# A change to a kernel

A Trainium2 kernel in Tile. Each change is traced through the code before it is run; then its result is given, and at the end why.

## The reference

~~~python
import numpy as np
import jax
import jax.numpy as jnp
def _softmax(x, axis=-1):
    return jax.nn.softmax(x, axis=axis)
def _gelu(x):
    return jax.nn.gelu(x, approximate=True)
def _silu(x):
    return jax.nn.silu(x)
def _sigmoid(x):
    return jax.nn.sigmoid(x)
def _layernorm(x, axis=-1, eps=1e-5):
    m = jnp.mean(x, axis=axis, keepdims=True)
    v = jnp.var(x, axis=axis, keepdims=True)
    return (x - m) / jnp.sqrt(v + eps)
def _scatter_add(tgt, idx, src, axis=0):
    return tgt.at[idx].add(src)
def _segment_sum(src, seg, n):
    return jax.ops.segment_sum(src, seg, n)
kernel_name = 'mk_gnn_resnorm_d1_gnn_768_125b85'
def setup_inputs(seed: int = 0):
    np.random.seed(seed)
    _w = jnp.asarray
    def _rec_inputs():
        import jax
        import jax.numpy as jnp
        _gk = jax.random.key(seed)
        x = -0.000364 + 1 * jax.random.normal(jax.random.fold_in(_gk, 1), (10000, 768), jnp.float32)
        _s = jax.random.randint(jax.random.fold_in(_gk, 2), (80000,), 0, 10000, jnp.int32)
        _d = jax.random.randint(jax.random.fold_in(_gk, 3), (80000,), 0, 10000, jnp.int32)
        _loop = jnp.arange(10000, dtype=jnp.int32)
        src = jnp.concatenate([_s, _d, _loop])
        dst = jnp.concatenate([_d, _s, _loop])
        _o = jnp.argsort(dst, stable=True)
        src = src[_o]
        dst = dst[_o]
        return x, src, dst
    x, src, dst = _rec_inputs()
    def _L0_gnn_setup():
        import jax, jax.numpy as jnp
        import numpy as np
        N_NODES = 20000
        N_EDGES = 160000
        IN_DIM = 768
        HID = 256
        HEADS = 4
        OUT_DIM = 768
        LN_EPS = 1e-05
        def _add_self_loops(edge_index, n):
            loop = jnp.arange(n, dtype=edge_index.dtype)
            return jnp.concatenate([edge_index, jnp.stack([loop, loop])], axis=1)
        def gat_conv(x, edge_index, W, a_src, a_dst, bias, heads, out_ch, concat):
            n = x.shape[0]
            ei = _add_self_loops(edge_index, n)
            src, dst = (ei[0], ei[1])
            xl = (x @ W).reshape(n, heads, out_ch)
            alpha_src = jnp.einsum('nhc,hc->nh', xl, a_src)
            alpha_dst = jnp.einsum('nhc,hc->nh', xl, a_dst)
            e = jax.nn.leaky_relu(alpha_src[src] + alpha_dst[dst], 0.2)
            m = jax.ops.segment_max(e, dst, num_segments=n)
            e = jnp.exp(e - m[dst])
            s = jax.ops.segment_sum(e, dst, num_segments=n)
            alpha = e / (s[dst] + 1e-16)
            msg = xl[src] * alpha[:, :, None]
            out = jax.ops.segment_sum(msg, dst, num_segments=n)
            out = out.reshape(n, heads * out_ch) if concat else out.mean(axis=1)
            return out + bias
        def layer_norm(x, g, b):
            mu = jnp.mean(x, axis=-1, keepdims=True)
            var = jnp.var(x, axis=-1, keepdims=True)
            return (x - mu) * jax.lax.rsqrt(var + LN_EPS) * g + b
        key = jax.random.key(seed)
        ks = jax.random.split(key, 16)
        s = 0.02
        HC = HID * HEADS
        return {'x': jax.random.normal(ks[0], (N_NODES, IN_DIM), jnp.float32), 'edge_index': jax.random.randint(ks[1], (2, N_EDGES), 0, N_NODES, jnp.int64 if jax.config.jax_enable_x64 else jnp.int32), 'W1': jax.random.normal(ks[2], (IN_DIM, HC), jnp.float32) * s, 'a_src1': jax.random.normal(ks[3], (HEADS, HID), jnp.float32) * s, 'a_dst1': jax.random.normal(ks[4], (HEADS, HID), jnp.float32) * s, 'b1': jnp.zeros((HC,), jnp.float32), 'g1': jnp.ones((HC,), jnp.float32), 'be1': jnp.zeros((HC,), jnp.float32), 'Wr1': jax.random.normal(ks[5], (IN_DIM, HC), jnp.float32) * s, 'br1': jnp.zeros((HC,), jnp.float32), 'W2': jax.random.normal(ks[6], (HC, OUT_DIM), jnp.float32) * s, 'a_src2': jax.random.normal(ks[7], (1, OUT_DIM), jnp.float32) * s, 'a_dst2': jax.random.normal(ks[8], (1, OUT_DIM), jnp.float32) * s, 'b2': jnp.zeros((OUT_DIM,), jnp.float32), 'g2': jnp.ones((OUT_DIM,), jnp.float32), 'be2': jnp.zeros((OUT_DIM,), jnp.float32), 'Wr2': jax.random.normal(ks[9], (HC, OUT_DIM), jnp.float32) * s, 'br2': jnp.zeros((OUT_DIM,), jnp.float32)}
    _L0_gnn_all = _L0_gnn_setup()
    _L0_gnn_in = {k: v for k, v in _L0_gnn_all.items() if k in ('W1', 'a_src1', 'a_dst1', 'b1', 'g1', 'be1', 'Wr1', 'br1', 'W2', 'a_src2', 'a_dst2', 'b2', 'g2', 'be2', 'Wr2', 'br2', )}
    del _L0_gnn_all
    return {
        "x": x,
        "src": src,
        "dst": dst,
        "L0_gnn_W1": _L0_gnn_in["W1"],
        "L0_gnn_a_src1": _L0_gnn_in["a_src1"],
        "L0_gnn_a_dst1": _L0_gnn_in["a_dst1"],
        "L0_gnn_b1": _L0_gnn_in["b1"],
        "L0_gnn_g1": _L0_gnn_in["g1"],
        "L0_gnn_be1": _L0_gnn_in["be1"],
        "L0_gnn_Wr1": _L0_gnn_in["Wr1"],
        "L0_gnn_br1": _L0_gnn_in["br1"],
        "L0_gnn_W2": _L0_gnn_in["W2"],
        "L0_gnn_a_src2": _L0_gnn_in["a_src2"],
        "L0_gnn_a_dst2": _L0_gnn_in["a_dst2"],
        "L0_gnn_b2": _L0_gnn_in["b2"],
        "L0_gnn_g2": _L0_gnn_in["g2"],
        "L0_gnn_be2": _L0_gnn_in["be2"],
        "L0_gnn_Wr2": _L0_gnn_in["Wr2"],
        "L0_gnn_br2": _L0_gnn_in["br2"],
    }
def reference(x, src, dst, L0_gnn_W1, L0_gnn_a_src1, L0_gnn_a_dst1, L0_gnn_b1, L0_gnn_g1, L0_gnn_be1, L0_gnn_Wr1, L0_gnn_br1, L0_gnn_W2, L0_gnn_a_src2, L0_gnn_a_dst2, L0_gnn_b2, L0_gnn_g2, L0_gnn_be2, L0_gnn_Wr2, L0_gnn_br2):
    import jax
    import jax.numpy as jnp
    def _L0_gnn_ref(x, edge_index, W1, a_src1, a_dst1, b1, g1, be1, Wr1, br1, W2, a_src2, a_dst2, b2, g2, be2, Wr2, br2):
        import jax, jax.numpy as jnp
        import numpy as np
        N_NODES = 20000
        N_EDGES = 160000
        IN_DIM = 768
        HID = 256
        HEADS = 4
        OUT_DIM = 768
        LN_EPS = 1e-05
        def _add_self_loops(edge_index, n):
            loop = jnp.arange(n, dtype=edge_index.dtype)
            return jnp.concatenate([edge_index, jnp.stack([loop, loop])], axis=1)
        def gat_conv(x, edge_index, W, a_src, a_dst, bias, heads, out_ch, concat):
            n = x.shape[0]
            ei = _add_self_loops(edge_index, n)
            src, dst = (ei[0], ei[1])
            xl = (x @ W).reshape(n, heads, out_ch)
            alpha_src = jnp.einsum('nhc,hc->nh', xl, a_src)
            alpha_dst = jnp.einsum('nhc,hc->nh', xl, a_dst)
            e = jax.nn.leaky_relu(alpha_src[src] + alpha_dst[dst], 0.2)
            m = jax.ops.segment_max(e, dst, num_segments=n)
            e = jnp.exp(e - m[dst])
            s = jax.ops.segment_sum(e, dst, num_segments=n)
            alpha = e / (s[dst] + 1e-16)
            msg = xl[src] * alpha[:, :, None]
            out = jax.ops.segment_sum(msg, dst, num_segments=n)
            out = out.reshape(n, heads * out_ch) if concat else out.mean(axis=1)
            return out + bias
        def layer_norm(x, g, b):
            mu = jnp.mean(x, axis=-1, keepdims=True)
            var = jnp.var(x, axis=-1, keepdims=True)
            return (x - mu) * jax.lax.rsqrt(var + LN_EPS) * g + b
        h0 = x
        h = gat_conv(x, edge_index, W1, a_src1, a_dst1, b1, HEADS, HID, True)
        h = layer_norm(h, g1, be1)
        h = jax.nn.relu(h)
        h = h + (h0 @ Wr1 + br1)
        h1 = h
        h = gat_conv(h, edge_index, W2, a_src2, a_dst2, b2, 1, OUT_DIM, False)
        h = layer_norm(h, g2, be2)
        h = h + (h1 @ Wr2 + br2)
        return h
    edge_index = jnp.stack([src, dst])
    x = _layernorm(x + _L0_gnn_ref(x, edge_index, L0_gnn_W1, L0_gnn_a_src1, L0_gnn_a_dst1, L0_gnn_b1, L0_gnn_g1, L0_gnn_be1, L0_gnn_Wr1, L0_gnn_br1, L0_gnn_W2, L0_gnn_a_src2, L0_gnn_a_dst2, L0_gnn_b2, L0_gnn_g2, L0_gnn_be2, L0_gnn_Wr2, L0_gnn_br2), axis=-1)
    return x
~~~

## The kernel

This version passes the check below. Parts that the changes do not touch are left out, as marked.

~~~python
import itertools
import math
from contextlib import ExitStack, contextmanager
import concourse.bass as bass
import concourse.tile as tile
from concourse import mybir
from concourse._compat import with_exitstack
from concourse.bass import ds
from concourse.masks import make_identity
F32 = mybir.dt.float32
I32 = mybir.dt.int32
BF16 = mybir.dt.bfloat16
# ... lines 13 to 15 left out
P = 128
# ... lines 17 to 24 left out
LISTS = 4
G = 4
# ... lines 27 to 38 left out
def slot_counts(n_nodes, n_edges):
    rate = max(n_edges / n_nodes - 1.0, 0.1)
    tails, term, below = [], math.exp(-rate), 0.0
    for k in range(DEGREES):
        below += term
        tails.append(max(n_nodes * (1.0 - below), 0.0))
        term *= rate / (k + 1)
    counts = []
    for t in range(-(-n_nodes // P)):
# ... lines 48 to 50 left out
        counts.append(min(k + 1, DEGREES - 2))
    return counts
@with_exitstack
def gnn_kernel(ctx, tc, x, x_cols, src, dst, src_col, dst_col, W1, a_src1, a_dst1, b1, g1, be1, Wr1, br1,
               W2, a_src2, a_dst2, b2, g2, be2, Wr2, br2, out, n_edges):
    nc = tc.nc
    N, D0 = out.shape
    H1, DH1 = a_src1.shape
    H2, DH2 = a_src2.shape
    C1, C2 = H1 * DH1, H2 * DH2
    R1, R2 = C1 + 2 * H1 + 1, C2 + 2 * H2
    NT = -(-N // P)
    NP = NT * P
    NCH = src_col.shape[1]
    NA = dst.shape[0] // (P * P)
    CAPS = slot_counts(N, n_edges)
    SLOTS = CAPS
    TURNS = list(range(NT - 1, -1, -2))
    TURNS += sorted(set(range(NT)) - set(TURNS))
    FIRST, TOTAL = [0] * NT, 0
    for t in TURNS:
        FIRST[t], TOTAL = TOTAL, TOTAL + SLOTS[t]
    PSUM = bass.MemoryType.PSUM
    K0, K1 = D0 // P, C1 // P
    dram = ctx.enter_context(tc.tile_pool(name="dram", bufs=1, space=bass.MemoryType.DRAM))
    table1 = dram.tile([NP + 1, R1], F32, name="table1")
    table2 = dram.tile([NP + 1, R2], F32, name="table2")
    res2 = dram.tile([NP, C2], F32, name="res2")
    h1_d = dram.tile([NT, P, C1], F32, name="h1_d")
    x_d = dram.tile([NT, P, D0], F32, name="x_d")
    shift = dram.tile([1, C2], F32, name="shift")
# ... lines 82 to 85 left out
    def psum_for_products():
        nonlocal ps_big, ps_tr
        with tc.tile_pool(name="ps_big", bufs=2, space=PSUM) as ps_big, \
                tc.tile_pool(name="ps_tr", bufs=2, space=PSUM) as ps_tr:
            yield
# ... lines 91 to 103 left out
    def spread(pool, v, name, queue=None):
        n = v.shape[-1] if len(v.shape) == 1 else v.shape[0] * v.shape[1]
        b = pool.tile([P, n], F32, name=name)
        (queue or nc.scalar).dma_start(b, bass.AP(tensor=v.tensor, offset=v.offset, ap=[[0, P], [1, n]]))
        return b
    def weights(pool, w, name, more=0):
        k, n = w.shape
# ... lines 111 to 113 left out
    def transposed(pool, a, n, name):
        k = n // P
        aT = pool.tile([P, k, P], F32, name=name)
        for j in range(0, k, BANK // P):
# ... lines 118 to 121 left out
            nc.scalar.copy(aT[:, j:j + m, :], p[:, :m, :])
        return aT
    def product(aT, w, n, pool=None):
        k = w.shape[1]
# ... lines 126 to 144 left out
    def prepare():
        with tc.tile_pool(name="prep", bufs=1, side="right") as pool, \
                tc.tile_pool(name="prep2", bufs=2, side="right") as pool2:
            rows = pool.tile([P, NA, P], I32, name="rows")
            nc.sync.dma_start(rows, bass.AP(tensor=dst.tensor, offset=0, ap=[[P, P], [P * P, NA], [1, P]]))
            nxt = pool.tile([P, NA, P], I32, name="nxt")
            nc.sync.dma_start(nxt, bass.AP(tensor=dst.tensor, offset=1, ap=[[P, P], [P * P, NA], [1, P]]))
# ... lines 152 to 155 left out
            yield
            yield
# ... lines 158 to 164 left out
            yield
# ... lines 166 to 169 left out
            NB = NT + 1
# ... lines 171 to 174 left out
            rest = pool.tile([P, NB], F32, name="rest")
            at = pool.tile([P, NB], I32, name="at")
            W, STEP = 8, 3
            yield
            def remainder(j, m, chunk):
# ... lines 180 to 182 left out
                nc.vector.reduce_sum(rest[:, j:j + m], below[:, :m], axis=AX.X)
            asked = []
            for j in range(0, NB, STEP):
# ... lines 186 to 192 left out
                for i in range(m):
                    nc.gpsimd.indirect_dma_start(
                        out=chunk[:, i, :], out_offset=None, in_=dst.rearrange("(c e) o -> c (e o)", e=P),
                        in_offset=bass.IndirectOffsetOnAxis(ap=at[:, j + i:j + i + 1], axis=0))
# ... lines 197 to 199 left out
                yield
# ... lines 201 to 203 left out
            nc.vector.scalar_tensor_tensor(first, whole, float(P), rest, op0=OP.mult, op1=OP.add)
# ... lines 205 to 208 left out
            assert NT < 256
# ... lines 210 to 218 left out
            before = pool.tile([P, NT + 1, D], BF16, name="before")
            nc.vector.memset(before[:, 0, :], 0.0)
            for j in range(NT):
                nc.vector.tensor_add(before[:, j + 1, :], before[:, j, :], hot[:, j, :])
                if j % 32 == 31:
                    yield
            ones = pool.tile([P, P], BF16, name="ones")
            nc.vector.memset(ones, 1.0)
# ... lines 227 to 235 left out
            yield
            yield
            p = ps_tr.tile([P, BANK // P, P], F32, name="tr")
            nc.tensor.matmul(p[:, 0, :D], ones, before[:, NT, :], start=True, stop=True)
# ... lines 240 to 253 left out
            def write(upto):
                nonlocal written
                for j in range(written, min(written + SCATTERS, upto)):
                    nc.gpsimd.indirect_dma_start(
                        out=order_d[j % LISTS][:, :],
                        out_offset=bass.IndirectOffsetOnAxis(ap=to[:, j:j + 1], axis=0),
# ... lines 260 to 262 left out
            for j in range(0, NT, W):
# ... lines 264 to 266 left out
                nc.tensor.matmul(p[:, :m * D], ones, before[:, j:j + m, :], start=False, stop=True)
# ... lines 268 to 273 left out
                if j // W % 2:
                    write(known)
                    known = j + m
                    yield
            while written < NT:
                write(NT)
                yield
            yield
            sorted_ = pool.tile([P, NT, 4], I32, name="sorted_")
            others = [pool.tile([P, NT, 4], I32, name=n) for n in ("rows", "nxt", "info")]
            with nc.allow_non_contiguous_dma(reason="16 bytes a node"):
                for to, d in zip([sorted_] + others, order_d):
                    nc.sync.dma_start(to, d.rearrange("(t p) f -> p t f", p=P))
                    yield
                nc.vector.tensor_scalar(less_rank, rank, -1.0, None, op0=OP.mult)
                nc.sync.dma_start(table1[:NP, R1 - 1:].rearrange("(p j) r -> p (j r)", p=P), less_rank)
                yield
# ... lines 291 to 302 left out
            def listed(t, window):
                m, k = window.shape[1:]
                v = [P, m, k]
                shape = [P, LISTS, CAPS[0]]
                have, got, eq = (pool2.tile(shape, F32, name=n, bufs=1)[:, :m, :k] for n in ("have", "got", "eq"))
# ... lines 308 to 319 left out
                for i in range(m):
                    c, d = FIRST[t + i], FIRST[t + i] + SLOTS[t + i]
# ... lines 322 to 324 left out
            for t in range(0, NT, LISTS):
                m, k = min(LISTS, NT - t), max(CAPS[t], 2)
                window = pool2.tile([P, LISTS, CAPS[0]], I32, name="window", bufs=3)[:, :m, :k]
                for i in range(m):
                    nc.gpsimd.indirect_dma_start(
                        out=window[:, i, :], out_offset=None, in_=src,
                        in_offset=bass.IndirectOffsetOnAxis(ap=begin[:, t + i:t + i + 1], axis=0))
# ... lines 332 to 334 left out
                yield
            yield
# ... lines 337 to 351 left out
            yield
            p = ps_tr.tile([P, BANK // P, P], F32, name="tr")
            nc.tensor.transpose(p[:, 0, :], worst.to_broadcast([P, P]), ident)
            nc.vector.reduce_max(wrong[:, 0:1], p[:, 0, :], axis=AX.X)
            nc.vector.tensor_scalar(fits, wrong[0:1, 0:1], 0.0, None, op0=OP.is_le)
    def gather(to, table, index, **more):
        nc.gpsimd.indirect_dma_start(out=to, out_offset=None, in_=table,
                                     in_offset=bass.IndirectOffsetOnAxis(ap=index, axis=0), **more)
    def divided(small, h_, acc, total, bias, heads, dh):
        inv = small.tile([P, heads], F32, name="inv")
        nc.vector.tensor_scalar(inv, total, 1e-16, None, op0=OP.add)
        nc.vector.reciprocal(inv, inv)
        for h in range(heads):
            s = slice(h * dh, (h + 1) * dh)
            if bias is None:
                nc.vector.tensor_scalar(h_[:, s], acc[:, s], inv[:, h:h + 1], None, op0=OP.mult)
            else:
                nc.vector.scalar_tensor_tensor(h_[:, s], acc[:, s], inv[:, h:h + 1], bias[:, s],
                                               op0=OP.mult, op1=OP.add)
    class Ring:
        def __init__(self, table, size, own, views, at=None):
            self.table, self.size, self.own, self.issued = table, size, own, 0
            self.at = at or list(range(TOTAL))
            self.views = views
# ... lines 376 to 382 stand in the diff
                    gather(self.slot(q), self.table[:, :], slots[:, q:q + 1], bounds_check=NP - 1,
                           oob_is_err=False)
                self.issued = q + 1
        def place(self, q):
            r = q % self.size
            for v in self.views:
                if r < v.shape[1]:
                    return v, r
                r -= v.shape[1]
        def slot(self, q):
            v, r = self.place(q)
            return v[:, r, :]
        def parts(self, lo, hi):
            while lo < hi:
                v, r = self.place(lo)
                m = min(hi - lo, v.shape[1] - r)
                yield lo, lo + m, v[:, r:r + m, :]
                lo += m
    def logits(small, ring, lo, hi, ad, heads, c, top=None):
        n = hi - lo
        e = small.tile([P, ring.size, heads], F32, name="e")[:, :n]
        for a, b, rows in ring.parts(lo, hi):
            nc.vector.tensor_tensor(e[:, a - lo:b - lo], rows[:, :, c + heads:c + 2 * heads],
                                    ad[:, None, :].to_broadcast([P, b - a, heads]), op=OP.add)
# ... lines 407 to 413 left out
        for a, b, rows in ring.parts(lo, hi):
            if not ring.own:
# ... lines 416 to 418 left out
    def normalised(small, e, heads, t):
# ... lines 420 to 424 left out
        nc.vector.tensor_mul(e, e, total[:, None, :].to_broadcast([P, e.shape[1], heads]))
    def doubled(e, t):
        nc.vector.tensor_scalar(e[:, 0], e[:, 0], loops[:, TURNS[t]:TURNS[t] + 1], None, op0=OP.mult)
    def multiply(row, e, dh):
        for h in range(e.shape[1]):
            s = slice(h * dh, (h + 1) * dh)
            nc.scalar.activation(row[:, s], row[:, s], AF.Copy, scale=e[:, h:h + 1])
    def weigh(acc, row, e, dh, first=None, shared=False):
        if shared:
            c = e.shape[1] * dh
            nc.vector.tensor_add(acc[:, :c], acc[:, :c], row[:, :c])
            return
        for h in range(e.shape[1]):
            s = slice(h * dh, (h + 1) * dh)
            nc.vector.scalar_tensor_tensor(acc[:, s], row[:, s], e[:, h:h + 1],
                                           (acc if first is None else first)[:, s], op0=OP.mult, op1=OP.add)
    def pieces(a, width):
        return [a[:, c:c + width] for c in range(0, a.shape[1], width)]
# ... lines 443 to 452 left out
    def scaled(to, parts, mean_and_deviation, g, b):
        mean, inv = mean_and_deviation
        c = 0
        for a in parts:
            d = c + a.shape[1]
# ... lines 458 to 460 left out
    def load(s, w):
        nc.sync.dma_start(s[:, :, :w.shape[1]], w.rearrange("(k p) n -> p k n", p=P))
# ... lines 463 to 467 left out
    w2, wr1 = (wp.tile([P, k, n], F32, name=s) for s, k, n in (("w2", K1, R2), ("wr1", K0, C1)))
    with tc.tile_pool(name="w1", bufs=1) as w1p, tc.tile_pool(name="l1", bufs=2) as io, \
            psum_for_products(), tc.manual_schedule():
        w1 = w1p.tile([P, K0, C1], F32, name="w1")
# ... lines 472 to 480 left out
        as_b, ad_b = spread(w1p, a_src1, "as1_b"), spread(w1p, a_dst1, "ad1_b")
        none = w1p.tile([P, R1], F32, name="none")[:1]
        nc.vector.memset(none[:, :C1], 0.0)
        nc.vector.memset(none[:, C1:], -BIG)
        nc.scalar.dma_start(table1[NP:NP + 1, :], none)
        nc.scalar.dma_start(table2[NP:NP + 1, :], none[:, C1 - C2:C1 + 2 * H2])
        b1_b = w1p.tile([P, R1], F32, name="none")[:, :C1]
        nc.scalar.dma_start(b1_b, bass.AP(tensor=b1.tensor, offset=b1.offset, ap=[[0, P], [1, C1]]))
        def weight_steps():
            with nc.allow_non_contiguous_dma(reason="1024 numbers"):
                nc.scalar.dma_start(br1_c, br1.rearrange("(k p) -> p k", p=P))
            yield
            yield
            brT = spread_br1(w1p, "brT")
            load(w2, W2)
            for i, a in enumerate((a_dst2, a_src2)):
                vec = spread(w1p, a, "a2")
                for k in range(K1):
                    yield
                    m = io.tile([P, C1], F32, name="scr")[:, :C2]
                    nc.vector.tensor_mul(m, w2[:, k, :C2], vec)
                    nc.scalar.activation(m, m, AF.Copy, accum_out=w2[:, k, C2 + i:C2 + i + 1])
            load(wr1, Wr1)
            yield
            q = product(brT, w2, R2)
            row = io.tile([P, R1], F32, name="row")
            nc.scalar.copy(row[:, :R2], q[:, :R2])
            nc.vector.tensor_add(lift, row[:, C2:C2 + 1], row[:, C2 + 1:R2])
            nc.scalar.dma_start(shift, row[0:1, :C2])
        steps = itertools.zip_longest(prepare(), weight_steps())
        for t in range(NT):
            p = product(xTs.pop(t), w1, C1)
            row = io.tile([P, R1], F32, name="row")
            nc.scalar.copy(row[:, :C1], p[:, :C1])
            for i, vec in enumerate((ad_b, as_b)):
                m = io.tile([P, C1], F32, name="scr")
                nc.vector.tensor_mul(m, p[:, :C1], vec)
                for h in range(H1):
                    s = slice(h * DH1, (h + 1) * DH1)
                    nc.scalar.activation(m[:, s], m[:, s], AF.Copy,
                                         accum_out=row[:, C1 + i * H1 + h:C1 + i * H1 + h + 1])
            nc.gpsimd.tensor_add(row[:, :C1], row[:, :C1], b1_b)
            load_x(t + 2)
            nc.sync.dma_start(table1[t * P:(t + 1) * P, :R1 - 1], row[:, :R1 - 1])
            next(steps, None)
        for _ in steps:
            pass
    SLOTS, FIRST = [SLOTS[t] for t in TURNS], [FIRST[t] for t in TURNS]
    SLOTS1, FIRST1 = SLOTS, FIRST
    turns = sorted(range(NT), key=lambda t: SLOTS[t] + 2 * (t >= NT - 2))
    turns.insert(-3, turns.pop())
    def begin_layer2(mem):
        rest = mem.shape[1]
        def at_end(n):
# ... lines 535 to 553 stand in the diff
        nc.scalar.add_instruction(mybir.InstLoadActFuncSet(name=nc.get_next_instruction_name(), act_func_set_id=6, engine=nc.scalar.engine))
        with tc.tile_pool(name="b1", bufs=1) as pool, tc.tile_pool(name="small1", bufs=2) as small, \
                tc.tile_pool(name="ps_acc1", bufs=1, space=PSUM) as ps_acc, \
                tc.tile_pool(name="ps_h1", bufs=2, space=PSUM) as ps_half, \
                tc.tile_pool(name="ps_r1", bufs=1, space=PSUM) as ps_r, tc.manual_schedule():
            ring = Ring(table1, RING1, {}, [mem.rearrange("p (k n) -> p k n", n=R1)])
            def fetch_x(t):
                xt = pool.tile([P, D0], F32, name="xt")
                gather(xt, x[:, :], nodes(t))
                nc.sync.dma_start(x_d[t], xt)
                return xt
            def halves(to, a):
                moves, per = [], BANK // P
                for j in range(0, to.shape[1], per):
                    m = min(per, to.shape[1] - j)
                    p = ps_half.tile([P, BANK], F32, name="half").rearrange("p (k n) -> p k n", n=P)
                    for i in range(m):
                        nc.tensor.transpose(p[:, i, :], a[:, (j + i) * P:(j + i + 1) * P], ident)
                    moves.append(lambda j=j, m=m, p=p: nc.scalar.copy(to[:, j:j + m, :], p[:, :m, :]))
                return moves
            def from_x(t):
                xT = pool.tile([P, K0, P], F32, name="xT")
                return xT, halves(xT, xt)
            xt = fetch_x(0)
            ring.fetch(SLOTS[0])
            g1_b, be1_b = (spread(pool, v, n) for v, n in ((g1, "g1"), (be1, "be1")))
            accs = [ps_acc.tile([P, 2 * BANK], F32, name=f"acc{i}") for i in range(2)]
            def on_pe(t):
                return min(max(SLOTS[t] // 2 - 5, 1), ON_PE1, SLOTS[t])
            def later_on_pe(t):
                return min(max((SLOTS[t] - 20) // 2, 1), ON_PE1)
            def summed(acc, diagonals, e, q, lo, hi, m):
# ... lines 586 to 589 left out
                for k in range(lo, hi):
                    for i in range(H1):
                        c, d = i * DH1, (i + 1) * DH1
                        nc.tensor.matmul(acc[:, c:d], diagonals[:, k * H1 + i, :], ring.slot(q + k)[:, c:d],
                                         start=(k == 0 and c % BANK == 0),
                                         stop=(k == m - 1 and (d % BANK == 0 or d == C1)),
                                         skip_group_check=True)
            def weights_of(t):
                n, m, at = SLOTS[t], on_pe(t), FIRST[t]
                cuts = cuts_of(t)
                ad = ring.slot(at)[:, C1:C1 + H1]
                if len(cuts) > 2:
                    own = ad
                    ad = small.tile([P, H1], F32, name="ad")
                    nc.vector.tensor_copy(ad, own)
                e, top = logits(small, ring, at, at + cuts[1], ad, H1, C1)
                yield {0: (e, None)}
# ... lines 607 to 614 left out
                for lo, hi in ((0, min(m, 2)), (min(m, 2), m)):
                    summed(acc, diagonals, e, at, lo, hi, m)
                    yield acc
                for lo, hi in zip(cuts[1:], cuts[2:]):
                    e, new = logits(small, ring, at + lo, at + hi, ad, H1, C1, top)
# ... lines 620 to 622 left out
                    yield
# ... lines 624 to 632 left out
                        nc.vector.tensor_mul(e, e, total[:, None, :].to_broadcast([P, hi - lo, H1]))
                    sums, m = accs[(t + 1) % 2], later_on_pe(t)
                    diagonals = pool.tile([P, ON_PE1 * H1, P], F32, name="diagonals")
                    summed(sums, diagonals, e, at + lo, 0, m, m)
                    yield lo, (e, fade)
                    nc.scalar.copy(ring.slot(at + lo)[:, :C1], sums)
                    yield
            def cuts_of(t):
                n = SLOTS[t]
                groups = 1 if n < PARTED else -(-2 * n // ring.size)
                size = 8 if groups == 2 else (n - 5) // groups
                return [0] + [n - size * g for g in range(groups - 1, -1, -1)]
            def by_vector(t, k):
                lo = max(c for c in cuts_of(t)[:-1] if c <= k)
                return k - lo >= (later_on_pe(t) if lo else on_pe(t))
            def shared(t, k):
                return by_vector(t, k) and (k - on_pe(t)) % SHARE > 0
            last = None
            full = None
            ready = []
            ahead = iter(())
            def store(t):
                nonlocal full
# ... lines 656 to 663 stand in the diff
            for move in moves:
                move()
            r = product(xT, wr1, C1, ps_r)
            for t in range(NT + 1):
                live, events = t < NT, []
                n = SLOTS[t] if live else 0
                first = done = on_pe(t) if live else 0
                cuts = cuts_of(t) if live else []
                if live and not ready:
                    ahead = weights_of(t)
                    ready += itertools.islice(ahead, 2)
                def row_of(k):
                    lo = max(c for c in es if c <= k)
                    return es[lo][0][:, k - lo], es[lo][1] if k == lo else None
                def multiplied(upto):
                    nonlocal done
                    while done < min(upto, n):
                        if shared(t, done):
                            multiply(ring.slot(FIRST[t] + done), row_of(done)[0], DH1)
                        done += 1
                if not live:
                    begin = begin_layer2(mem)
                    next(begin)
# ... lines 687 to 690 left out
                if last:
                    r_before, means = last
                    stats = deviation(small, pieces(means[:, :C1], BANK))
# ... lines 694 to 700 left out
                if last:
                    h = pool.tile([P, C1], F32, name="h")
                    scaled(h, [means[:, :C1]], stats, g1_b, be1_b)
                    nc.vector.scalar_tensor_tensor(h, h, 0.0, r_before[:, :C1], op0=OP.max, op1=OP.add)
                if not live:
                    begun = next(begin)
# ... lines 707 to 712 left out
                def by_wr1():
                    nonlocal r
                    if live and t:
                        r = product(xT, wr1, C1, ps_r)
                by_wr1()
                def to_layer2():
# ... lines 719 to 721 left out
                    for c in range(0, R2, BANK):
                        q = ps_half.tile([P, BANK], F32, name="half")[:, :min(BANK, R2 - c)]
                        for j in range(K1):
                            nc.tensor.matmul(q, hT[:, j, :], w2[:, j, c:c + q.shape[1]],
                                             start=(j == 0), stop=(j == K1 - 1))
                        full.append((c, q))
                if last:
                    events.append((cuts[1] - 2 * LEAD if len(cuts) > 2 else first + 2, to_layer2))
                def next_x():
                    nonlocal xt
                    xt = fetch_x(t + 1)
                if t and t + 1 < NT:
                    events.append((first + 2, next_x))
# ... lines 735 to 742 left out
                for k in range(n):
# ... lines 744 to 751 left out
                    if k + 2 in cuts[1:-1]:
                        next(later)
                    weights, fade = row_of(k)
                    if fade is not None:
                        for h in range(H1):
                            s = slice(h * DH1, (h + 1) * DH1)
                            nc.vector.scalar_tensor_tensor(acc[:, s], acc[:, s], fade[:, h:h + 1], ring.slot(FIRST[t] + k)[:, s],
                                                           op0=OP.mult, op1=OP.add)
                    if by_vector(t, k):
                        weigh(acc, ring.slot(FIRST[t] + k), weights, DH1, shared=shared(t, k))
                    ring.fetch(FIRST[t] + k + 1 + ring.size)
                    due(k)
                due(DEGREES)
                ready += itertools.islice(ahead, max(2 - len(ready), 0))
                last = None
                if live:
                    last = r, acc
            store(NT - 1)
        return begun
    def ordered_layer2(mem, begun):
        nonlocal ps_big
        SLOTS = [SLOTS1[t] for t in turns]
        FIRST = list(itertools.accumulate([0] + SLOTS[:-1]))
        at = [FIRST1[t] + k for t in turns for k in range(SLOTS1[t])]
# ... lines 776 to 789 stand in the diff
                    nc.sync.dma_start(hT, h1_d[turns[t]])
                    nc.sync.dma_start(xt, x_d[turns[t]])
# ... lines 792 to 804 stand in the diff
                n = SLOTS[t]
                return [0, n // 2, n] if n >= PARTED2 else [0, n]
            def weights_of(t):
                n, at, cuts = SLOTS[t], FIRST[t], cuts_of(t)
                ad = small.tile([P, H2], F32, name="ad")
                nc.vector.tensor_add(ad, ring.slot(at)[:, C2:C2 + H2], lift)
                to = rs[t][:, C2:2 * C2 - ON_PE2]
                def summed(e, lo, hi):
                    for k in range(lo, hi):
                        if (k - lo) % G == 0:
                            diagonals = pool.tile([P, G, P], F32, name="diagonals", bufs=DIAGONALS)
                        nc.scalar.activation(diagonals[:, (k - lo) % G, :], ident, AF.Copy, scale=e[:, k - lo, :])
                        nc.tensor.matmul(to, diagonals[:, (k - lo) % G, :], ring.slot(at + k)[:, ON_PE2:C2],
                                         start=False, stop=(k == n - 1), skip_group_check=True)
                def add_b2():
                    nc.tensor.matmul(to, ones, b2_b[0:1, ON_PE2:], start=False, stop=False, skip_group_check=True)
                e, top = logits(small, ring, at, at + cuts[1], ad, H2, C2)
                yield {0: (e, None)}
                if len(cuts) == 2:
                    normalised(small, e, H2, turns[t])
                    add_b2()
                else:
                    doubled(e, turns[t])
                    total = small.tile([P, H2], F32, name="total")
                    nc.vector.reduce_sum(total, e.rearrange("p k h -> p h k"), axis=AX.X)
                summed(e, 0, cuts[1])
                yield
                for lo, hi in zip(cuts[1:], cuts[2:]):
                    e, new = logits(small, ring, at + lo, at + hi, ad, H2, C2, top)
# ... lines 834 to 836 left out
                    yield
# ... lines 838 to 847 left out
                    yield lo, (e, fade)
            def residual(t):
                hT, xt = ins.pop(t)
                r = ps_big.tile([P, 2 * BANK], F32, name="big")
                for c in range(0, C2, BANK):
                    d = min(C2, c + BANK)
                    nc.tensor.matmul(r[:, c:d], ident, xt[:, c:d], start=True, stop=False,
                                     skip_group_check=True)
                    for j in range(K1):
                        nc.tensor.matmul(r[:, c:d], hT[:, j, :], wr2[:, j, c:d], start=False,
                                         stop=(j == K1 - 1 and d < C2),
                                         skip_group_check=True)
                return r
            def norms(t, h, r, means):
                stats = deviation(small, [a for m in means for a in pieces(m, C2 - ON_PE2)])
                yield
                scaled(h, means, stats, g2_b, be2_b)
                nc.vector.tensor_add(h, h, r[:, :C2])
                mean, inv = deviation(small, pieces(h, C2 // 2))
                yield
                less = small.tile([P, 1], F32, name="less")
                nc.vector.scalar_tensor_tensor(less, mean, -1.0, inv, op0=OP.mult, op1=OP.mult)
                o = pool.tile([P, C2], F32, name="out")
                nc.scalar.activation(o, h, AF.Identity, bias=less, scale=inv)
                yield
                nc.gpsimd.indirect_dma_start(
                    out=out, out_offset=bass.IndirectOffsetOnAxis(ap=nodes(turns[t]), axis=0),
                    in_=o, in_offset=None, bounds_check=N - 1, oob_is_err=False)
            assert C2 % BANK and C2 % BANK + C2 - ON_PE2 <= BANK
            q = ps_big.tile([P, 2 * BANK], F32, name="big")
# ... lines 878 to 890 stand in the diff
                    ahead = weights_of(t)
                    ready += itertools.islice(ahead, 2)
# ... lines 893 to 899 stand in the diff
                    ahead = weights_of(t + 1)
                    turn = min(max(n // 3, cuts[-2] + 1, n + cuts_of(t + 1)[1] + 4 * LEAD - ring.size), n - LEAD)
                for k in range(n):
                    if k + LEAD in cuts[1:-1]:
                        next(later)
                    if k + 1 in cuts[1:-1]:
                        lo, es_lo = next(later)
                        es[lo] = es_lo
                    if k in (turn, turn + LEAD):
                        ready += itertools.islice(ahead, 1)
                    if k in (LEAD, 2 * LEAD, 3 * LEAD):
                        next(last, None)
                    lo = max(c for c in es if c <= k)
                    weights, fade = es[lo]
                    row = ring.slot(FIRST[t] + k)
                    if k == 0 and len(cuts) > 2:
                        nc.vector.tensor_scalar(acc[:, :ON_PE2], row[:, :ON_PE2], weights[:, 0], None, op0=OP.mult)
                    else:
                        if k == lo and fade is not None:
                            nc.vector.scalar_tensor_tensor(acc[:, :ON_PE2], acc[:, :ON_PE2], fade, b2_b[:, :ON_PE2],
# ... lines 920 to 935 stand in the diff
    def general_path():
        def scaled_norm(small, a, n, g, b):
            mean, inv = inverse_deviation(small, a, n)
            nc.vector.scalar_tensor_tensor(a, a, mean, g, op0=OP.subtract, op1=OP.mult)
            nc.vector.scalar_tensor_tensor(a, a, inv, b, op0=OP.mult, op1=OP.add)
        def plain_norm(small, a, n):
            mean, inv = inverse_deviation(small, a, n)
            nc.vector.tensor_scalar(a, a, mean, inv, op0=OP.subtract, op1=OP.mult)
        def after_layer1(work, small, acc, total, xt, wr1, w2, wr2, vec):
            b1_b, g1_b, be1_b, br1_b = vec
            h = work.tile([P, C1], F32, name="h")
            r = product(transposed(work, xt, D0, "xT"), wr1, C1)
            rb = work.tile([P, C1], F32, name="rb")
            nc.vector.tensor_add(rb, r[:, :C1], br1_b)
            divided(small, h, acc, total, b1_b, H1, DH1)
            scaled_norm(small, h, C1, g1_b, be1_b)
            nc.vector.scalar_tensor_tensor(h, h, 0.0, rb, op0=OP.max, op1=OP.add)
            hT = transposed(work, h, C1, "hT")
            q = product(hT, w2, R2)
            row = work.tile([P, R2], F32, name="row")
            nc.scalar.copy(row, q[:, :R2])
            q = product(hT, wr2, C2)
            nc.vector.tensor_add(xt, q[:, :C2], xt)
            return row, xt
        def after_layer2(keep, small, acc, total, r2, vec):
            b2_b, g2_b, be2_b = vec
            h = keep.tile([P, C2], F32, name="h")
            divided(small, h, acc, total, b2_b, H2, DH2)
            scaled_norm(small, h, C2, g2_b, be2_b)
            nc.vector.tensor_add(h, h, r2)
            plain_norm(small, h, C2)
            return h
        def layer2_vectors(pool):
            b2_b, g2_b, be2_b, br2_b = (spread(pool, v, n) for v, n in
                                        ((b2, "b2"), (g2, "g2"), (be2, "be2"), (br2, "br2")))
            nc.vector.tensor_add(be2_b, be2_b, br2_b)
            return b2_b, g2_b, be2_b
        def rows_of(t):
            return min(P, N - t * P)
        def find_bounds(bounds):
            with tc.tile_pool(name="find", bufs=1) as pool:
                rows = pool.tile([P, NA, P], I32, name="rows")
                nc.sync.dma_start(rows, bass.AP(tensor=dst.tensor, offset=0,
# ... lines 979 to 997 left out
                at = pool.tile([P, NA * P], F32, name="at")
# ... lines 999 to 1007 left out
        def attend_chunks(keep, work, small, lists, table, row, heads, dh, t):
# ... lines 1009 to 1011 left out
            acc = keep.tile([P, row], F32, name="gacc")
            nc.sync.dma_start(acc, table[t * P:(t + 1) * P, :])
# ... lines 1014 to 1026 left out
            with tc.For_i(lo, hi, G) as i:
                idx = small.tile([P, G], I32, name="idx")
                nc.vector.tensor_copy(idx, srcs[:, ds(i, G)])
                own = small.tile([P, G], F32, name="own")
                nc.vector.tensor_scalar(own, dsts[:, ds(i, G)], float(-t * P), None, op0=OP.add)
                xg = work.tile([P, G, row], F32, name="gx")
                for g in range(G):
                    gather(xg[:, g, :], table[:, :], idx[:, g:g + 1])
                hot = work.tile([P, G, P], F32, name="ghot")
                nc.vector.tensor_tensor(hot, node[:, None, :].to_broadcast([P, G, P]),
                                        own[:, :, None].to_broadcast([P, G, P]), op=OP.is_equal)
# ... lines 1038 to 1043 left out
                nc.scalar.copy(hotT, ph)
# ... lines 1045 to 1098 left out
        with ExitStack() as s:
            s.enter_context(psum_for_products())
            lp = s.enter_context(tc.tile_pool(name="lists", bufs=1))
# ... lines 1102 to 1106 left out
            wr2 = weights(lp, Wr2, "wr2")
            vec1 = [None] + [spread(lp, v, n) for v, n in ((g1, "g1"), (be1, "be1"), (br1, "br1"))]
            find_bounds(bounds)
            lists = (srcs, dsts, bounds)
            with tc.tile_pool(name="gkeep", bufs=1) as keep, tc.tile_pool(name="gwork", bufs=1) as work, \
                    tc.tile_pool(name="gsmall", bufs=1) as small:
                for t in range(NT):
                    xt = keep.tile([P, D0], F32, name="xt")
# ... lines 1115 to 1119 left out
                    row, r2 = after_layer1(work, small, acc, total, xt, wr1, w2, wr2, vec1)
                    nc.sync.dma_start(table2[t * P:(t + 1) * P, :], row)
                    nc.sync.dma_start(res2[t * P:(t + 1) * P, :], r2)
            with tc.tile_pool(name="gv2", bufs=1) as vp, tc.tile_pool(name="gkeep2", bufs=1) as keep, \
                    tc.tile_pool(name="gwork2", bufs=1) as work, tc.tile_pool(name="gsmall2", bufs=1) as small:
                vec2 = layer2_vectors(vp)
                for t in range(NT):
                    r2 = keep.tile([P, C2], F32, name="r2")
                    nc.sync.dma_start(r2, res2[t * P:(t + 1) * P, :])
                    acc, total = attend_chunks(keep, work, small, lists, table2, R2, H2, DH2, t)
# ... lines 1130 to 1140 left out
_FLOATS = ["W1", "a_src1", "a_dst1", "b1", "g1", "be1", "Wr1", "br1",
           "W2", "a_src2", "a_dst2", "b2", "g2", "be2", "Wr2", "br2"]
def kernel(**inputs):
# ... lines 1144 to 1148 left out
    n_edges = src.shape[0]
    used, n_chunks = chunk_counts(n_edges)
    def filled(a, n, value):
        b = np.full(n * P, value, a.dtype)
        b[:a.shape[0]] = a
        return b.reshape(n, P)
    n, d = x.shape
# ... lines 1156 to 1168 left out
    shape = x.shape
    arrays = {f"in_{k}_dram": a for k, a in arrays.items()}
    nc = bacc.Bacc("TRN2", target_bir_lowering=False, num_devices=1)
    args = [nc.dram_tensor(k, a.shape, mybir.dt.from_np(a.dtype), kind="ExternalInput").ap()
            for k, a in arrays.items()]
    out = nc.dram_tensor("out_0_dram", shape, F32, kind="ExternalOutput").ap()
# ... lines 1175 to 1178 left out
~~~

## The check

Each version is built for the chip and then run in the instruction-level simulator with its race detector on. The run must end, and the outputs must be finite and agree with the reference within bounds. A version can fail by a data race, a semaphore race, a deadlock, NaN or inf, wrong values, a read of memory that it has not written, or a refusal by the build. The simulator fills memory that was never written with NaN and refuses most reads of bytes that still belong to an earlier tile. Tile gives a tile its slot at its first write; tiles of one tag take their slots in the order in which the code first writes them, while other ready work may be reordered; a deadlock over slots is found when the kernel is built. The race detector takes semaphore waits and drains, with what follows from them, as order. Queue order serves between TensorE's matmuls and transposes, except in the row-tile case below; on another engine it does not order a compute instruction's write after an earlier compute instruction's read, whatever the distance. It also counts as data races, when nothing orders them, two engines on one PSUM bank and 32-partition quadrant, reads included; two matmuls from different row tiles of one tiling mode into one bank and quadrant; and two Pool instructions in which different Q7 cores both read or both write the same 16 partitions, the cores being counted from each operand's start partition. A wait on an engine's compute instruction covers its earlier compute instructions. Most reads of SBUF or PSUM bytes last written under another tensor's name are refused, padding included.

## Change 1, to the kernel above

~~~diff
--- before.py
+++ after.py
@@ -376,7 +376,8 @@
         def fetch(self, upto):
             for q in range(self.issued, min(upto, TOTAL)):
                 if q in self.own:
-                    nc.sync.dma_start(self.slot(q), self.table[self.own[q] * P:(self.own[q] + 1) * P, :])
+                    queue = nc.gpsimd if 0 < q < self.size else nc.sync
+                    queue.dma_start(self.slot(q), self.table[self.own[q] * P:(self.own[q] + 1) * P, :])
                 elif q < self.size or self.own:
                     gather(self.slot(q), self.table[:, :], slots[:, self.at[q]:self.at[q] + 1])
                 else:
@@ -535,19 +536,23 @@
             nonlocal rest
             rest -= n
             return mem[:, rest:rest + n]
-        firsts = [(at_end(C1), at_end(D0)) for _ in range(min(2, NT))]
+        firsts = [(at_end(C1), at_end(D0)) for _ in range(min(3, NT))][::-1]
         for t, (hT, xt) in enumerate(firsts):
             nc.sync.dma_start(hT, h1_d[turns[t]])
             nc.sync.dma_start(xt, x_d[turns[t]])
         wr2 = wr1.rearrange("p k n -> p (k n)")[:, :K1 * C2].rearrange("p (k n) -> p k n", n=C2)
         load(wr2, Wr2)
         br, ones = at_end(C2), at_end(P)
+        vectors = {}
+        for name, v in (("b2", b2), ("shift", shift), ("be2", be2), ("br2", br2), ("g2", g2)):
+            vectors[name] = at_end(C2)
+            nc.sync.dma_start(vectors[name], bass.AP(tensor=v.tensor, offset=v.offset, ap=[[0, P], [1, C2]]))
         yield
         nc.vector.memset(ones, 1.0)
         nc.vector.tensor_scalar(br, wr2[:, 0, :], br1_c[:, 0:1], None, op0=OP.mult)
         for k in range(1, K1):
             nc.vector.scalar_tensor_tensor(br, wr2[:, k, :], br1_c[:, k:k + 1], br, op0=OP.mult, op1=OP.add)
-        yield wr2, firsts, br, ones, rest
+        yield wr2, firsts, vectors, br, ones, rest
     def nodes(t):
         return order[:, TURNS[t]:TURNS[t] + 1]
     def ordered_layer1(mem):
@@ -656,8 +661,11 @@
                 row = pool.tile([P, R2], F32, name="row")
                 for c, q in full:
                     nc.scalar.copy(row[:, c:c + q.shape[1]], q)
+                    if t == NT - 1 and c + q.shape[1] < R2:
+                        nc.sync.dma_start(table2[TURNS[t] * P:(TURNS[t] + 1) * P, c:c + q.shape[1]], row[:, c:c + q.shape[1]])
                 full = None
-                nc.sync.dma_start(table2[TURNS[t] * P:(TURNS[t] + 1) * P, :], row)
+                c = c if t == NT - 1 else 0
+                nc.sync.dma_start(table2[TURNS[t] * P:(TURNS[t] + 1) * P, c:], row[:, c:])
             xT, moves = from_x(0)
             xt = fetch_x(1)
             ring.fetch(RING1)
@@ -776,14 +784,14 @@
         with tc.tile_pool(name="b2", bufs=1) as pool, tc.tile_pool(name="small2", bufs=2) as small, \
                 tc.tile_pool(name="ps_acc2", bufs=2, space=PSUM) as ps_acc, \
                 tc.tile_pool(name="ps_q2", bufs=3, space=PSUM) as ps_big, tc.manual_schedule():
-            wr2, firsts, br, sums_of, rest = begun
+            wr2, firsts, vectors, br, sums_of, rest = begun
             parts = pieces(w2.rearrange("p k n -> p (k n)")[:, :6 * C1], C1)
             held = mem.shape[1] // R2
             tail = pool.tile([P, RING2 - held, R2], F32, name="ring")
             views = [mem[:, :held * R2].rearrange("p (k n) -> p k n", n=R2), tail]
             ring = Ring(table2, RING2, dict(zip(FIRST, (TURNS[t] for t in turns))), views, at)
             def fetch_x(t):
-                if t < 2:
+                if t < len(firsts):
                     hT, xt = firsts[t]
                 else:
                     hT, xt = parts[t % 2], parts[2 + t % 2][:, :D0]
@@ -792,13 +800,12 @@
                 return hT.rearrange("p (k n) -> p k n", n=P), xt
             ins = {0: fetch_x(0)}
             ring.fetch(SLOTS[0])
-            adds = [spread(pool, shift, "out", nc.sync)]
-            b2_b = spread(pool, b2, "b2", nc.sync)
             ins[1] = fetch_x(1)
-            g2_b, be2_b = (spread(pool, v, n, nc.sync) for v, n in ((g2, "g2"), (be2, "be2")))
-            nc.vector.tensor_add(b2_b, b2_b, adds[0][:, :C2])
-            adds.append(spread(pool, br2, "out", nc.sync))
-            assert SLOTS[0] <= rest // R2 and NT > 1
+            b2_b, g2_b, be2_b = (pool.tile([P, C2], F32, name=n) for n in ("b2", "g2", "be2"))
+            nc.vector.tensor_add(b2_b, vectors["b2"], vectors["shift"])
+            nc.vector.tensor_add(be2_b, vectors["be2"], vectors["br2"])
+            nc.scalar.copy(g2_b, vectors["g2"])
+            assert SLOTS[0] <= rest // R2 and NT > 3
             ones = pool.tile([1, P], F32, name="ones")
             nc.vector.memset(ones, 1.0)
             def cuts_of(t):
@@ -878,13 +885,14 @@
             for c in range(0, C2, BANK):
                 d = min(C2, c + BANK)
                 nc.tensor.matmul(q[:, c:d], sums_of, br[:, c:d], start=True, stop=True)
+            nc.vector.tensor_add(be2_b, be2_b, q[:, :C2])
             rs = {t: residual(t) for t in range(2)}
             last = iter(())
             ready, ahead = [], iter(())
             assert max(SLOTS) <= ring.size
             for t in range(NT):
                 n = SLOTS[t]
-                if 0 < t < NT - 1:
+                if 1 < t < NT - 1:
                     rs[t + 1] = residual(t + 1)
                 h = parts[4 + t % 2][:, :C2]
                 if not ready:
@@ -893,7 +901,10 @@
                 es, later, cuts = dict(ready[0]), ahead, cuts_of(t)
                 acc = ps_acc.tile([P, BANK], F32, name="acc")
                 if not t:
+                    ins[2] = fetch_x(2)
+                    rs[2] = residual(2)
                     ring.fetch(RING2)
+                    ins[3] = fetch_x(3)
                 next(last, None)
                 ready, ahead, turn = [], iter(()), n
                 if t + 1 < NT:
@@ -920,16 +931,13 @@
                                                            op0=OP.mult, op1=OP.add)
                         weigh(acc, row, weights[:, k - lo], ON_PE2, None if k else b2_b)
                     ring.fetch(FIRST[t] + k + 1 + ring.size)
-                    if t + 2 < NT and k == n // 2:
+                    if t > 1 and t + 2 < NT and k == n // 2:
                         ins[t + 2] = fetch_x(t + 2)
                 ready += itertools.islice(ahead, 2 - len(ready))
                 for _ in last:
                     pass
-                if not t:
-                    nc.vector.tensor_add(be2_b, be2_b, adds[1])
-                    nc.vector.tensor_add(be2_b, be2_b, q[:, :C2])
                 last = norms(t, h, rs[t], [acc, rs[t][:, C2:2 * C2 - ON_PE2]])
-                if t + 2 < NT and t + 2 not in ins:
+                if t > 1 and t + 2 < NT and t + 2 not in ins:
                     ins[t + 2] = fetch_x(t + 2)
             for _ in last:
                 pass
~~~

### Trace

1. Hunks in order.
- H1, `Ring.fetch`: own-row loads with `0 < q < self.size` move from `nc.sync` to `nc.gpsimd`. Only layer 2's ring has `own`.
- H2, `begin_layer2`: `firsts` grows to three pairs, reversed. Five `at_end(C2)` regions of `mem` get broadcast DMAs. `rest` shrinks.
- H3, `store`: for `t == NT - 1` the `table2` store is split by column chunk.
- H4: `begun` carries `vectors`; `fetch_x` uses `len(firsts)`.
- H5: the `spread` calls go. `b2`, `g2`, `be2` tiles are written from `vectors`. The assert becomes `NT > 3`.
- H6: `be2_b += q` moves before the loop; in-loop `residual` starts at `t = 2`. PSUM tag `big`, pool `ps_q2`, `bufs=3`.
- H7: trip 0 adds `fetch_x(2)`, `residual(2)`, `fetch_x(3)`.
- H8: later `fetch_x` calls need `t > 1`; the two `be2_b` adds leave trip 0.

2. Numbers. N = 10000, NT = 79, D0 = 768, C1 = 1024, C2 = 768, R1 = 1033, R2 = 770, K1 = 8, BANK = 512 fp32.

3. H1. Is the plain DMA legal on GpSimd? Source is DRAM `table2`, destination an SBUF ring slot, both fp32, 128 rows of 770. No PSUM operand and no transpose is involved. Its Pool neighbours are the `gather` calls into other slots of the same views. Tile tracks the read of `table2` against `store` whichever queue issues it. The slot written is still `self.slot(q)`, so values do not move.

4. H3, t = 78. `full` holds c = 0 (512 wide) and c = 512 (258 wide). Chunk 0: 512 < 770, so columns 0:512 are stored after their copy. Chunk 1: 770 < 770 is false. After the loop `c` is 512, so `row[:, 512:]` is stored. The two DMAs are disjoint and cover all 770 columns. For other t, `c = 0` gives the old full store. `c` is assigned within `store`, so it is local and bound by the loop.

5. H2, space in `mem`. Old carve: 2 × 1792 + 768 + 128 = 4480 elements. New: 3 × 1792 + 896 + 5 × 768 = 10112, which is 5632 more, about 7.3 rows of 770. The guard is `assert SLOTS[0] <= rest // R2`, where `SLOTS[0]` belongs to `turns[0]`, the smallest key of the sort. The size of `mem` is left out, so the quotient cannot be formed. The pool `b2` does not grow: it keeps tiles `b2`, `g2`, `be2`, `out`.

6. H2, writers before readers. `h1_d[turns[2]]` must be stored before `begin_layer2` runs at t = NT. The key `SLOTS[t] + 2 * (t >= NT - 2)` pushes the last two layer-1 tiles back; the counts from `slot_counts` are left out, so membership of `turns[:3]` cannot be computed. `shift` is written by `nc.scalar.dma_start(shift, row[0:1, :C2])` in the first phase, and the new access pattern names `v.tensor` with the same offset as `spread` did. The writes into `mem` land on layer-1 ring bytes under the same tile name. Tile 77's ring reads are traced earlier, and so are tile 78's, so each write waits on those of its own bytes. At t = NT, `n = 0` and no ring slot is read.

7. The carved regions overlap layer 2's ring, since `held = mem.shape[1] // R2`. Does a ring write precede a read of them in trace order? `ring.fetch(SLOTS[0])` stays below `rest` by the assert. The next fetch is `ring.fetch(RING2)` in trip 0. Readers of the carved bytes:
- `vectors`: two `tensor_add` and one `nc.scalar.copy`, traced before the loop.
- `br`, `sums_of`: the chain that sums `br` in `begin_layer2` and the `q` matmuls, before the loop.
- `firsts[0]`, `firsts[1]`: `residual(0)`, `residual(1)`, before the loop.
- `firsts[2]`: `rs[2] = residual(2)`, the line just above `ring.fetch(RING2)`.

One candidate remains: `weights_of(0)` is advanced twice before this, and it reads only slots below `SLOTS[0]`. Every reader precedes the overwrite, and Tile adds the write-after-read waits.

8. Tag `big`, three slots of two banks. First writes: `q`, `rs[0]`, `rs[1]`, then `rs[2]` in trip 0. The fourth needs a release. The readers of `q` are now only `nc.vector.tensor_add(be2_b, be2_b, q[:, :C2])`, traced before the loop. It needs `be2_b` from `vectors` and the `q` matmuls, none behind `rs[2]`. So `rs[2]` takes the slot of `q`. In the old place, at the end of trip 0, that add would have sat behind trip 0's vector work, and `rs[2]` with it; the move removes that wait. The add has one PSUM input and one SBUF input, which VectorE allows.

9. Later trips. Trip 1: `1 < 1` is false, no residual; `rs[0..2]` live. `norms(0)` is driven by `last` in trip 1 and drained by `for _ in last` at its end. Trip 2 opens with `residual(3)`, needing the slot of `rs[0]`, whose last reader `tensor_add(h, h, r[:, :C2])` was traced in trip 1. Trip 40 makes `rs[41]` in the slot of `rs[38]`, finished in trip 39. Trip 77 makes `rs[78]`; trip 78 makes none. `weights_of(t + 1)` needs `rs[t + 1]`: `rs[1]` and `rs[2]` exist for trips 0 and 1. Banks: 2 + 6 = 8, unchanged.

10. `ins`. Entries 0, 1 precede the loop; 2, 3 come in trip 0. `fetch_x(3)` writes `parts[1]` and `parts[3]`, views of `w2`, whose layer-1 readers are traced earlier. Trip 2 pops `ins[3]`, then `fetch_x(4)` writes `parts[0]`, `parts[2]`. Trip 3 pops `ins[4]`, and `fetch_x(5)` overwrites `parts[1]` after `residual(3)`. Trip 76 fetches 78. Without `t > 1`, trip 0 would refetch popped entry 2; the guard prevents that. `h` uses `parts[4]`, `parts[5]`, apart from these.

11. PSUM bits for `rs[2]`. The start flag at c = 512 clears the written bits of that whole bank, as the Trainium skill, page "PSUM — Partial Sum Buffer", states. `to` is columns 768 onward in that bank, so its first `start=False` matmul overwrites. That page warns that a second start in the bank breaks an open group. Matmuls for `rs[1]` run in between, but in another tile and other banks, so no start reaches the bank of `rs[2]`.

12. Values. `b2_b = b2 + shift` as before. `be2_b = be2 + br2 + q` is the same sum, now complete before `norms(0)`. `g2_b` is a copy. Removed waits were those of four `spread` loads and two uses of tag `out`; the first `out` tile is now `o` in `norms(0)`, fully written by its activation. The reversal only moves addresses: `firsts[t]` is loaded and read with the same t.

13. Weighing. No printed line gives a certain fault. Open items rest on left-out numbers: the assert of step 5 and `turns[2]` of step 6. The riskiest new access is `residual(2)` reading `firsts[2]` inside ring memory and taking a fourth `big` tile. It is closed by its place above `ring.fetch(RING2)` and by the moved `be2_b += q`. The version is expected to pass.

Verdict before the run: it passes the check (chance of passing: 77 in 100).

### Result

The version passed the check. It also gave the right result on a Trainium2 chip.

## Why change 1 passed

A near version gave wrong values:

~~~text
output 0 (10000, 768): relative error 9.650e-02 (under 2e-2 is asked for); farthest at (4420, 44): -1.2561631202697754 for 2.4101641178131104
~~~

From that version to this one:

~~~diff
--- before.py
+++ after.py
@@ -902,7 +902,8 @@
                 acc = ps_acc.tile([P, BANK], F32, name="acc")
                 if not t:
-                    ring.fetch(RING2)
                     ins[2] = fetch_x(2)
                     rs[2] = residual(2)
+                    ring.fetch(RING2)
+                    ins[3] = fetch_x(3)
                 next(last, None)
                 ready, ahead, turn = [], iter(()), n
@@ -931,5 +932,5 @@
                         weigh(acc, row, weights[:, k - lo], ON_PE2, None if k else b2_b)
                     ring.fetch(FIRST[t] + k + 1 + ring.size)
-                    if t and t + 2 < NT and k == n // 2:
+                    if t > 1 and t + 2 < NT and k == n // 2:
                         ins[t + 2] = fetch_x(t + 2)
                 ready += itertools.islice(ahead, 2 - len(ready))
@@ -937,5 +938,5 @@
                     pass
                 last = norms(t, h, rs[t], [acc, rs[t][:, C2:2 * C2 - ON_PE2]])
-                if t and t + 2 < NT and t + 2 not in ins:
+                if t > 1 and t + 2 < NT and t + 2 not in ins:
                     ins[t + 2] = fetch_x(t + 2)
             for _ in last:
~~~

The risk is that `firsts[2]` is carved by `at_end` from the end of `mem`, while layer 2's ring view `mem[:, :held * R2]` spans nearly all of `mem`. The rule comes from the code: both are views of one tile, so Tile orders their accesses as traced, and a read returns what was last written before it. Here `rs[2] = residual(2)` stands above `ring.fetch(RING2)`, so the matmuls read `hT` and `xt` first and the gathers wait for them.

The near version has `ring.fetch(RING2)` above `rs[2] = residual(2)`. Rows of `table2` then land on `firsts[2]` before it is read. The accesses are ordered, written and under one name, so no race or stale read is reported; the residual of tile `turns[2]` is finite and wrong. If the measure is root-mean-square, which is not printed, one tile of 79 with errors as large as its values gives a share of sqrt(1/79) = 0.11, near the reported 9.650e-02. Node 4420 is likely in that tile; the message does not say.

The near version's `if t and t + 2 < NT` fetches entry 3 in trip 1, before `residual(3)` in trip 2, which looks sound (not run alone). The earlier kernel was protected by `rs = {t: residual(t) for t in range(2)}`, which read both carved pairs before the loop.

The trace in hindsight. The forecast was right. Step 7 decided it: it listed the readers of the carved bytes and found `rs[2] = residual(2)` just above `ring.fetch(RING2)`, the line whose move separates the two versions. Step 8 closed the slot question with the moved `be2_b` add. Step 12 miscounts: five `spread` loads were removed (`shift`, `b2`, `g2`, `be2`, `br2`), not four, and two of the five were the uses of tag `out`. Step 10 overstates the guard for trip 0: `fetch_x(2)` takes the `firsts` branch and issues no DMA, so a second call would load nothing. Neither slip touches the verdict. Steps 5 and 6 rested on left-out numbers: the size of `mem` and the slot counts. The pass settles both for these shapes: the assert `SLOTS[0] <= rest // R2` holds, and `h1_d[turns[2]]` is stored before it is loaded. The wait that step 8 gives for the add's old place is not run.

To carry over. When a change parks prefetched data in a region of a tile that a ring later reuses, list every reader of that region and check that each is traced before the fetch that overwrites it. A wrong order there shows as wrong values, not as a race.
